# A change to a kernel

A Trainium2 kernel in raw Bass. Each change is traced through the code before it is run; then its result is given, and at the end why.

## The inputs

From the reference program:

~~~python
kernel_name = 'mk_gnn_resnorm_d1_gnn_r16_466f2a'
~~~

The reference program's inputs, by name, type and shape:

~~~text
x: float32 [3125, 128]
src: int32 [100000]
dst: int32 [100000]
edge_type_5: int32 [100000]
L0_gnn_W_Q: float32 [5, 8, 128, 16]
L0_gnn_W_K: float32 [5, 8, 128, 16]
L0_gnn_W_V: float32 [5, 8, 128, 16]
L0_gnn_attn_bias: float32 [5, 8]
L0_gnn_out_proj_w: float32 [128, 128]
L0_gnn_out_proj_b: float32 [128]
L0_gnn_ln_gamma: float32 [128]
L0_gnn_ln_beta: float32 [128]
~~~

## The kernel

This version passes the check below. Parts that the changes do not touch are left out, as marked.

~~~python
import concourse.bass as bass
from concourse import mybir
from contextlib import ExitStack
from dataclasses import dataclass, field
N = 3125
E = 100000
R = 5
H = 8
D = 16
C = 128
NB = 25
NQ = 196
HQ = 100
NQP = 2 * HQ
NT = 4 * NQ
KEYS = N * R
DUP_ROW = KEYS + 128
ROWS = 16128
QW = C + H
AW = C + H
NEG = -1.0e9
FAR = -1.0e30
LOW = -1.0e38
TINY = 2.0 ** -100
EPS = 1e-5
SPAN = 24
SLOTS = 64
KR = 15
OR = 3
AR = 4
MR = 3
PUT_M = range(1, 64)
LOGS = 63
PF = 3
POOL = 12160
COUNT = 21
STG = 4
G = 3
STREAM = 66
NW = STREAM
LASTW = NW - 1
QW512 = 512
GH = G * R * H
MROW = 641
# ... lines 45 to 48 left out
ALU = mybir.AluOpType
ACT = mybir.ActivationFunctionType
AX = mybir.AxisListType
def low_block(q):
    return max(16 * q - 30, 0) // 128
def last_block(q):
    return min((16 * q + 58) // 128, NB - 1)
def turn_of(m):
    if m < 192:
        return m // G, m % G
    if m < NQ:
        return 64 + (m - 192) // 2, (m - 192) % 2
    return STREAM, m - NQ
def quad_of(m):
    i, g = turn_of(m)
    return STREAM * g + i
def home(m):
    if m in (1, 2):
        return KR + m - 1
    if m >= NQ:
        return KR + m - NQ
    return m % KR
FIRST_Q = (0, 8, 16, 17)
def need(b):
    return min(m for m in range(NQ) if low_block(quad_of(m)) <= b <= last_block(quad_of(m)))
LATER_Q = sorted((b for b in range(NB) if b not in FIRST_Q), key=need)
QSTEPS = 7
HALVES = {0: 0, 3: 1}
for _n, _b in enumerate(LATER_Q):
    assert QSTEPS * _n + 6 <= need(_b) - 2, (_n, _b, need(_b))
def query_loads(s):
    def step(m):
        blocks = range(low_block(quad_of(m)), last_block(quad_of(m)) + 1)
        return max([m - 3] + [QSTEPS * LATER_Q.index(b) + 6 for b in blocks if b in LATER_Q])
    return [m for m in range(3, NQ) if step(m) == s]
class Region:
    def __init__(self, ap):
        self.ap = ap
        self.off = 0
# ... lines 88 to 101 left out
def counts(steps):
    n, at = 0, {}
    for name, times in steps:
        n += times
        at[name] = n
    return at
END = 193
FRONT = [*range(192), 192, 194, 196, 193, 195, 197]
IN_RING = 183
EARLY_HOT, FREE_HOT, KEPT_HOT = 183, 187, 191
BY_POOL = range(183, 192)
LATE = 19
LATE_ROOTS = [(4, 1), (5, 1), (6, 1), (4, 2), (5, 2), (6, 2), (7, 1), (8, 1), (9, 1), (7, 2), (8, 2), (9, 2)]
def root_count(g, k):
    return 2 * g + k if g < 4 else 9 + LATE_ROOTS.index((g, k))
VSET = counts([
# ... lines 118 to 126 left out
def steps_of(bound):
    runs, q = [], 0
    while q < NQ:
        end = q
        while end < NQ and bound(end) == bound(q):
            end += 1
        runs.append((q, end, bound(q)))
        q = end
    return runs
LIMITS = [steps_of(lambda q: 128 * (last_block(q) + 1) - 26), steps_of(lambda q: 128 * low_block(q))]
PSET = counts([("id0", 1), ("id", 1), ("pid", 1), ("io32", 1), ("io5", 1), ("ones", 1),
               ("lims", len(LIMITS[0]) + len(LIMITS[1]))])
PIECES = ((0, 2), (2, 6), (6, 13), (13, NB))
X_IN = {4: 0, 8: 1, 12: 2, 16: 3, 20: 4}
X_ADD = {s + 6: k for s, k in X_IN.items()}
def runs(i, lo, hi, shift, size, *more):
    at = [t for t in range(lo + 1, hi) if (512 * i + t + shift) % size == 0 or t in more]
    ends = [lo, *at, hi]
    return list(zip(ends, ends[1:]))
def reach(i, kind):
    lo, hi = {"forward": (0, 512), "backward": (-64, 512), "shift": (-64, 448),
              "total": (-128, 448), "weigh": (-128, 384)}[kind]
    if i == 0:
        lo = 0
    if i == LASTW:
        hi = 576
    return lo, hi
RING = 2048
def forward_runs(i):
    return runs(i, *reach(i, "forward"), 0, 1024, 512)
def backward_runs(i):
    return runs(i, *reach(i, "backward"), 0, RING, 512)[::-1]
def shift_runs(i):
    return runs(i, *reach(i, "shift"), 0, 512)
def sum_runs(i):
    return runs(i, *reach(i, "shift"), 64, RING, 512)
def total_runs(i):
    return runs(i, *reach(i, "total"), 64, RING, 512)[::-1]
def norm_runs(i):
    return runs(i, *reach(i, "weigh"), 64, RING)
def weigh_runs(i):
    return runs(i, *reach(i, "weigh"), 0, RING)
FORWARD = counts([(i, len(forward_runs(i))) for i in range(NW)])
BACKWARD = counts([(i, len(backward_runs(i))) for i in range(NW)])
SHIFT = counts([(i, len(shift_runs(i))) for i in range(NW)])
SUM = counts([(i, len(sum_runs(i))) for i in range(NW)])
TOTAL = counts([(i, len(total_runs(i))) for i in range(NW)])
NORM = counts([(i, len(norm_runs(i))) for i in range(NW)])
WEIGH = counts([(i, len(weigh_runs(i))) for i in range(NW)])
# ... lines 176 to 189 left out
SIZES = (5, 5, 5, 4, 1, 1, 1, 1, 1, 1)
LAST_FRONTS = {186: 195, 187: 196, 188: 196, 189: 197, 190: 197, 191: 197,
               192: 199, 193: 199, 194: 200, 195: 200, 196: 201, 197: 201}
def collected_in(t):
    return t + 2 if t % 3 == 2 else t + 1
def added_in(t):
    return (collected_in(t) + 2) // 3 * 3
# ... lines 197 to 210 left out
        last = max(f for f in range(NQ + 2) if low_block(quad_of(f)) <= d <= last_block(quad_of(f)))
# ... lines 212 to 232 left out
def build(nc, x_t, x_b, w_kv, w_q, w_o, params, edges, natural, firsts, out):
    ctx = ExitStack()
    with ctx:
        def sb(name, shape, dt=F32):
            return ctx.enter_context(nc.sbuf_tensor(name, shape, dt))
        def ps(name, shape, dt=F32):
            return ctx.enter_context(nc.psum_tensor(name, shape, dt))
        def sem(name):
            return ctx.enter_context(nc.semaphore(name))
        def sems(name, n):
            return [sem(f"{name}{k}") for k in range(n)]
        KV = nc.dram_tensor("KVtab", [NB * 640, 2 * C], F32).ap()
        QT = nc.dram_tensor("Qtab", [NB * 640, QW], F32).ap()
        QF = nc.dram_tensor("Qfast", [NB * 640, C], F32).ap()
        MX = nc.dram_tensor("MXtab", [ROWS, H], F32).ap()
        ACC = nc.dram_tensor("ACCtab", [ROWS, AW], F32).ap()
        RK = nc.dram_tensor("Ktab", [NQP, 512], BF16).ap()
        MT = nc.dram_tensor("Mtab", [NQP, 2 * MROW], BF16).ap()
# ... lines 251 to 253 left out
        wq = sb("wq", [128, R, C])
# ... lines 255 to 266 left out
        ident = sb("ident", [128, 128])
# ... lines 268 to 274 left out
        pp = [ps(f"pp{i}", [128, 512]) for i in range(4)]
        LT = ps("LT", [128, 1536])
        pp += [LT[:, 0:512], LT[:, 512:1024], ps("pp6", [128, 512]), LT[:, 1024:1536]]
        put = LT[0:GH, 512:1536].bitcast(BF16).rearrange("p (e k) -> p e k", k=2)
        LW = LT[:, 1184:1472].rearrange("p (i j g h) -> p i j g h", i=3, j=4, g=G)
# ... lines 280 to 283 left out
        W = early.take([2, R, C])
# ... lines 285 to 300 left out
        spare = Region(hb.rearrange("p m c -> p (m c)"))
# ... lines 302 to 321 left out
        L = room.take([NT * H])
# ... lines 323 to 330 left out
        GX = room.take([H, 128])
        gmx = room.take([H])
        ex = room.take([H])
        EV = room.take([AW])
# ... lines 335 to 372 left out
        LX = sb("LX", [128, 4, G, H])
        LM = sb("LM", [128, 2, 4 * G, R, H])
# ... lines 375 to 403 left out
        q_expanded, q_times_k, logit = sem("q_expanded"), sem("q_times_k"), sem("logit")
# ... lines 405 to 409 left out
        attn, nodes, weighed, collected, added = (
            sem("attn"), sem("nodes"), sem("weighed"), sem("collected"), sem("added"))
        late_x, weights_kept, pool_weighed = sem("late_x"), sem("weights_kept"), sem("pool_weighed")
        projected, resid, mean1 = sem("projected"), sem("resid"), sem("mean1")
# ... lines 414 to 419 left out
        def group(o):
            return [g for g, members in enumerate(plan.groups) if o in members][0]
        def quads_until(i):
            return len([m for m in range(NQ) if turn_of(m)[0] <= i])
        def collected_until(s):
            return sum(len(v) for k, v in plan.fronts.items() if collected_in(k) <= s)
        def added_until(s):
            return sum(len(v) for k, v in plan.fronts.items() if added_in(k) <= s)
        def parts(ap):
            return ap.rearrange("p (r c) -> p r c", c=C)
        def lift(e, b, to, w, r0, r1):
            return e.matmul(to, xT[:, b * 128:(b + 1) * 128],
                            w[:, r0:r1, :].rearrange("p r c -> p (r c)"), start=True, stop=True)
        def way(e):
            e.wait_ge(vset, VSET["flag"])
            reg = e.alloc_register("way")
            e.reg_load(reg, flag[0:1, 0:1])
            return e.snap(reg, min_val=0, max_val=1)
        def window(e, regs, table, k, scale, last):
            base = k - k % 8
            n = min(8, last - base)
            if k % 8 == 0:
                e.load(regs[:n], table[0:1, base:base + n])
            return e.snap(regs[k % 8], min_val=0, max_val=(N - 1) * scale)
        def at_ring(buf, i, lo, hi, shift):
            p = (512 * i + lo + shift) % RING
            return buf[:, p:p + hi - lo]
        def turned_at(i, lo, hi):
            return LT[0:GH, lo:hi] if lo >= 0 else carry[:, 64 + lo:64 + hi]
        def mask_at(i, kind, lo, hi, shift):
            if lo >= 512:
                i, lo, hi = i + 1, lo - 512, hi - 512
            return mk[:, i % MR, 128 + shift + lo:128 + shift + hi, 1 - kind]
        def bank_of(n):
            if n == 66:
                return pp[3][:, 96:192]
            return pp[{64: 2, 65: 3}.get(n, 6)][:, 0:96]
        def backward_mask(i, lo, hi):
            if i in PUT_M:
                return put[:, 128 + lo:128 + hi, 1]
            return mask_at(i, 0, lo, hi, 1)
        def sum_mask(i, lo, hi):
            if i in PUT_M:
                return put[:, 127 + lo:127 + hi, 0]
            return mask_at(i, 1, lo, hi, 0)
        def total_mask(i, lo, hi):
            if i in PUT_M:
                return put[:, 128 + lo:128 + hi, 0]
            return mask_at(i, 1, lo, hi, 1)
        def threefold(f):
            if f < END - 12:
                k, bank = (f + 2) % 3, pp[0]
            elif f < END - 10:
                k, bank = f - END + 12, pp[1]
            else:
                k, bank = (f - END + 10) % 3, pp[(f - END + 10) // 3 % 2]
            return bank[:, 0:288].rearrange("p (r k n) -> p r k n", r=3, k=3)[:, :, k, :]
        def sums_at(f):
            return threefold(f)[:, 0, :]
        def project_at(o):
            if o < LATE:
                k = plan.done[step_of[o]].index(o)
                return pp[0][:, 128 * (k + 3):128 * (k + 4)]
            return {19: pp[7][:, 0:128], 20: pp[5][:, 0:128], 21: pp[5][:, 128:256],
                    22: pp[7][:, 128:256], 23: pp[7][:, 256:384], 24: pp[5][:, 256:384]}[o]
        def hot_at(f):
            if f < EARLY_HOT:
                return ohn[:, f % AR, :, :]
            return ohp[:, f - EARLY_HOT, :, :] if f < KEPT_HOT else ohl[:, f - KEPT_HOT, :, :]
        def mark_nodes(e, f, numbers):
            q = quad_of(FRONT[f])
            return e.tensor_tensor(hot_at(f), reln[:, 4 * q:4 * q + 4, None].broadcast_to([128, 4, 32]),
                                   numbers[:, None, :].broadcast_to([128, 4, 32]), ALU.is_equal)
        def weighed_at(f):
            if f >= IN_RING:
                return kv[:, home(FRONT[f]), :, 0:C]
            return av[:, f % AR, :].rearrange("p (j c) -> p j c", j=4)
        def late_features(o):
            return stc[:, o - LATE, :] if o - LATE < R else xqT[:, 0, :]
        def kept_weights(i):
            return av[:, 0, 96 * (i - 61):96 * (i - 60)]
        def weigh_quad(e, f, weights):
            m = FRONT[f]
            g = turn_of(m)[1]
            return e.tensor_tensor(
                weighed_at(f).rearrange("p j (h d) -> p j h d", d=D),
                kv[:, home(m), :, C:2 * C].rearrange("p j (h d) -> p j h d", d=D),
                weights[:, 32 * g:32 * g + 32].rearrange("p (j h) -> p j h", j=4)[:, :, :, None].broadcast_to(
                    [128, 4, H, D]), ALU.mult)
# ... lines 509 to 536 left out
        def table_stored(e):
            for k in range(STG):
                e.wait_ge(kv_stored[k], 16 * len(range(k, NB, STG)))
        def early_made(e):
            e.wait_ge(vset, VSET["eb 3"])
        def queries_stored(e):
            for n in range(len(FIRST_Q)):
                e.wait_ge(qf_stored[n], 16)
        def sync_general(e):
            e.dma_start(xs.rearrange("p b c -> p (b c)"), x_b).then_inc(xb_in[0], 16)
            e.wait_ge(g_fill, 2)
            e.dma_start(MX.rearrange("(p r) c -> p r c", p=128),
                        fillm[:, None, :].broadcast_to([128, ROWS // 128, H])).then_inc(tab_filled, 16)
            e.dma_start(ACC.rearrange("(p r) c -> p r c", p=128),
                        filla[:, None, :].broadcast_to([128, ROWS // 128, AW])).then_inc(tab_filled, 16)
            for b in range(NB):
                e.wait_ge(q_packed, b + 1)
# ... lines 554 to 572 left out
            def load_keys(m):
                if m == 0:
                    e.wait_ge(rk_stored, 2 * 16)
                if m >= 3:
                    e.wait_ge(keys_dist, m - 2)
                q = quad_of(m)
                e.dma_start(rkb[:, m % 3, :], RK[q:q + 1, :].partition_broadcast(128)).then_inc(rk_in[m % 3], 16)
            def load_q(m):
                q = quad_of(m)
                for b in range(low_block(q), last_block(q) + 1):
                    if b in FIRST_Q:
                        e.wait_ge(qf_stored[FIRST_Q.index(b)], 16)
                    else:
                        n = LATER_Q.index(b)
                        e.wait_ge(tq_stored[n % 2], 16 * (n // 2 + 1))
                if m >= 3:
                    e.wait_ge(q_expanded, m - 2)
                e.dma_start(qwin[:, m % 3, :],
                            QF[bass.ds(window(e, kq, kbm, m, R, NQ), 128), :]).then_inc(qwin_in[m % 3], 16)
            def load_x(n):
                if n >= 2:
                    e.wait_ge(qsum, 2 * (n - 2) + 2)
                b = LATER_Q[n]
                e.dma_start(xqT[:, n % 2, :], x_t[:, b * 128:(b + 1) * 128]).then_inc(xq_in[n % 2], 16)
            def load_masks(i):
                if i == 0:
                    e.wait_ge(mt_stored, 2 * 16)
                if i >= MR:
                    e.wait_ge(full_sum, TOTAL[i - MR])
                for g in range(G):
                    q = STREAM * g + i
                    e.dma_start(mk[g * R * H:(g + 1) * R * H, i % MR, :, :].rearrange("p e k -> p (e k)"),
                                MT[q:q + 1, :].partition_broadcast(R * H)).then_inc(mask_in[i % MR], 16)
            def put_early(n):
                e.wait_ge(vset, VSET[f"eb {n}"])
                q = FIRST_Q[n]
                e.dma_start(QF[q * 640:(q + 1) * 640, :].rearrange("(p r) c -> p (r c)", r=R),
                            eqb[:, n, :, :].rearrange("p r c -> p (r c)")).then_inc(qf_stored[n], 16)
# ... lines 611 to 648 left out
        def sync(e):
            sync_setup(e)
            with e.If(way(e)):
                sync_general(e)
            with e.Else():
                sync_fast(e)
                queries_stored(e)
            table_stored(e)
            e.wait_ge(rk_stored, 2 * 16)
            e.wait_ge(mt_stored, 2 * 16)
            e.wait_ge(clamp_in, G * 16)
        def scalar_setup(e):
            for k, (lo, hi) in enumerate(PIECES):
                e.dma_start(xT[:, lo * 128:hi * 128], x_t[:, lo * 128:hi * 128]).then_inc(xT_in[k], 16)
            e.dma_start(wq.rearrange("p r c -> p (r c)"), w_q).then_inc(qw_in, 16)
            e.dma_start(small[:, :], params.partition_broadcast(128)).then_inc(small_in, 16)
            e.dma_start(woT[:, :], w_o).then_inc(small_in, 16)
# ... lines 666 to 689 left out
        def scalar_fast(e):
# ... lines 691 to 717 left out
            def exp_shift(i):
                lo, hi = reach(i, "shift")
                e.wait_ge(below, SHIFT[i])
                if i >= 1:
                    e.wait_ge(run_sum, SUM[i - 1])
                e.activation(Et[:, 0:hi - lo], at_ring(Xb, i, lo, hi, 64), ACT.Exp, scale=-1.0).then_inc(exped, 1)
            def keep_turned(i):
                e.wait_ge(below, SHIFT[i])
                e.activation(carry[:, :], LT[0:GH, 448:512], ACT.Copy).then_inc(carried, 1)
            def put_masks(i):
                e.wait_ge(mask_in[i % MR], 48 * (i // MR + 1))
                e.wait_ge(full_sum, TOTAL[i - 1])
                for lo, hi in ((0, 512), (512, 640)):
                    if lo:
                        e.wait_ge(spread_out, i + 1)
                    e.activation(LT[0:GH, 512 + lo:512 + hi],
                                 mk[:, i % MR, 1 + lo:1 + hi, :].rearrange("p e k -> p (e k)").bitcast(F32),
                                 ACT.Copy).then_inc(masks_put, 1)
            def log_total(i):
                lo, hi = reach(i, "weigh")
                e.wait_ge(full_sum, TOTAL[i])
                to = Tt[:, 0:hi - lo]
                if i < LOGS:
                    e.wait_ge(below, SHIFT[i])
                    e.wait_ge(carried, i + 1)
                    to = logs[:, 0:hi - lo]
                e.activation(to, Tt[:, 0:hi - lo], ACT.Ln, bias=tiny[0:GH, 0:1]).then_inc(logged, 1)
            def exp_weigh(i):
                lo, hi = reach(i, "weigh")
                e.wait_ge(normed, NORM[i])
                for a, b in weigh_runs(i):
                    if i >= 4:
                        e.wait_ge(attn, i - 3)
                    e.activation(at_ring(Wb, i, a, b, 0), Yt[:, a - lo:b - lo], ACT.Exp, scale=-1.0).then_inc(weight, 1)
            def root(g, k):
                lo, hi = plan.groups[g][0], plan.groups[g][-1] + 1
                y = sd[:, k - 1, lo % 10:(hi - 1) % 10 + 1]
                if k == 1:
                    e.wait_ge(mean1, 2 * hi)
                else:
                    e.wait_ge(mean2, hi)
                e.activation(y, mv[:, k - 1, lo % 10:(hi - 1) % 10 + 1, 1], ACT.Ln, bias=epst[:, 0:1]).then_inc(root_log, 1)
                e.wait_ge(root_log, root_count(g, k))
                e.activation(y, y, ACT.Exp, scale=-0.5).then_inc(root_done, 1)
# ... lines 762 to 783 left out
            def keep_weights(i):
                e.wait_ge(attn, i + 1)
                e.wait_ge(collected, IN_RING - 2)
                e.activation(kept_weights(i), bank_of(i), ACT.Copy).then_inc(weights_kept, 1)
            keys(NQ - 1)
            keep_weights(61)
# ... lines 790 to 804 left out
        def scalar(e):
            scalar_setup(e)
            with e.If(way(e)):
                scalar_general(e)
            with e.Else():
                scalar_fast(e)
        def vector_setup(e):
# ... lines 812 to 844 left out
            e.wait_ge(qw_in, 16)
            e.tensor_scalar(wq[:, :, :], wq[:, :, :], 0.25, None, ALU.mult).then_inc(vset, 1)
            e.wait_ge(edges_in, 3 * 16)
            e.scalar_tensor_tensor(kvi[:, :], est[:, 1, 0:NT], 5.0, est[:, 2, 0:NT], ALU.mult, ALU.add).then_inc(vset, 1)
            e.scalar_tensor_tensor(keyf[:, :], est[:, 0, 0:NT], 5.0, est[:, 2, 0:NT], ALU.mult, ALU.add).then_inc(vset, 1)
            e.tensor_tensor(reln[:, :].rearrange("p (q j) -> p q j", j=4),
                            est[:, 0, 0:4 * G * STREAM].rearrange("p (q j) -> p q j", j=4),
                            n0f[:, 0:G * STREAM, None].broadcast_to([128, G * STREAM, 4]), ALU.subtract).then_inc(vset, 1)
            e.wait_ge(vset, VSET["reln"])
            e.wait_ge(pset, PSET["io32"])
# ... lines 855 to 898 left out
            def early_queries(n):
                e.wait_ge(q_lift, n + 1)
                e.tensor_copy(eqb[:, n, 0:4, :], parts(pp[6 + n % 2][:, :])).then_inc(vset, 1)
                e.wait_ge(q4_lift, n + 1)
                e.tensor_copy(eqb[:, n, 4, :], pp[5 - n % 2][:, 0:C]).then_inc(vset, 1)
            for n in range(len(FIRST_Q)):
                early_queries(n)
        def vector_general(e):
# ... lines 907 to 923 left out
            with e.Fori(0, NT) as i:
# ... lines 925 to 955 left out
                e.tensor_tensor(GX[:, 0:4, :], LB0[:, :].rearrange("p (h j) -> p h j", h=4),
                                ne[:, None, :].broadcast_to([128, 4, 128]), ALU.add).then_inc(ga_vec, 1)
                e.tensor_tensor(GX[:, 4:8, :], LB1[:, :].rearrange("p (h j) -> p h j", h=4),
                                ne[:, None, :].broadcast_to([128, 4, 128]), ALU.add).then_inc(ga_vec, 1)
                e.wait_ge(ga_vec, i * 21 + 19)
                e.tensor_reduce(gmx[:, :], GX[:, :, :], AX.X, ALU.max).then_inc(ga_vec, 1)
# ... lines 962 to 964 left out
            with e.Fori(0, NT) as i:
# ... lines 966 to 975 left out
                e.tensor_tensor(
                    EV[:, 0:C].rearrange("p (h d) -> p h d", d=D), gkv[:, C:2 * C].rearrange("p (h d) -> p h d", d=D),
                    EV[:, C:AW, None].broadcast_to([128, H, D]), ALU.mult).then_inc(gb_vec, 1)
                e.wait_ge(gb_mm, i * 2 + 2)
                e.tensor_tensor(up[:, :], ga[:, :], TT, ALU.add).then_inc(gb_vec, 1)
                e.wait_ge(acc_put, i * 16 + 16)
            for b in range(NB):
# ... lines 983 to 987 left out
                for r in range(R):
                    e.tensor_tensor(
                        ca[:, r, 0:C].rearrange("p (h d) -> p h d", d=D), ca[:, r, 0:C].rearrange("p (h d) -> p h d", d=D),
                        cs[:, r, :, None].broadcast_to([128, H, D]), ALU.mult).then_inc(gc_vec, 1)
                e.wait_ge(gc_vec, 9 * b + 7)
                e.tensor_reduce(cg[:, :], ca[:, :, 0:C].rearrange("p r c -> p c r"), AX.X, ALU.add).then_inc(gc_vec, 1)
# ... lines 994 to 1024 left out
        def vector_fast(e):
            n0 = [e.alloc_register(f"n0{m}") for m in range(8)]
            last_n0 = [e.alloc_register(f"ln{m}") for m in range(NQ + 2 - 192)]
            def first_node(m):
                if m < 192:
                    return window(e, n0, n0m, m, 1, NQ + 2)
                return e.snap(last_n0[m - 192], min_val=0, max_val=N - 1)
            def add(f):
                m = FRONT[f]
                lo, hi = (1, 32) if m in (1, 2) else (0, 1) if m >= NQ else (0, 32)
                to = aggT[:, bass.ds(first_node(m), 32)][:, lo:hi]
                if f:
                    e.wait_ge(added, f)
                e.tensor_tensor(to, to, sums_at(f)[:, lo:hi], ALU.add).then_inc(added, 1)
            def residual(o):
                if o >= 10:
                    e.wait_ge(n2_done, o - 9)
                    e.wait_ge(out_put[o % 10], 16 * (o // 10))
                e.tensor_tensor(hb[:, o % 10, :], project_at(o), xs[:, plan.order[o], :], ALU.add).then_inc(resid, 1)
            def bias(k):
                e.wait_ge(xb_in[k], 16)
                e.tensor_tensor(xs[:, 5 * k:5 * k + 5, :], xs[:, 5 * k:5 * k + 5, :],
                                bob[:, None, :].broadcast_to([128, 5, C]), ALU.add).then_inc(x_ready, 1)
            def shift(i):
                base = reach(i, "backward")[0]
                e.wait_ge(full_max, BACKWARD[i])
                if i >= 1:
                    e.wait_ge(carried, i)
                if i >= 2:
                    e.wait_ge(normed, NORM[i - 2])
                for a, b in shift_runs(i):
                    e.scalar_tensor_tensor(at_ring(Xb, i, a, b, 64), Mt[:, a - base:b - base], clamp[:, 0:1],
                                           turned_at(i, a, b), ALU.max, ALU.subtract).then_inc(below, 1)
            def total(i):
                base = reach(i, "total")[0]
                e.wait_ge(run_sum, SUM[i])
                if i >= 1:
                    e.wait_ge(normed, NORM[i - 1])
                for k, (a, b) in enumerate(total_runs(i)):
                    if k:
                        e.wait_ge(full_sum, (TOTAL[i - 1] if i else 0) + k)
                    e.tensor_tensor_scan(
                        Tt[:, a - base:b - base][:, ::-1], total_mask(i, a, b)[:, ::-1],
                        at_ring(Sb, i, a, b, 64)[:, ::-1], 0.0 if k == 0 else Tt[:, b - base:b - base + 1],
                        ALU.mult, ALU.max).then_inc(full_sum, 1)
            def times_key(m):
                e.wait_ge(q_expanded, m + 1)
                e.wait_ge(kv_in[m % 6], 64 * (m // 6 + 1))
                if m >= 1:
                    e.wait_ge(logit, m)
                e.tensor_tensor(
                    prod[:, :].rearrange("p (j c) -> p j c", j=4),
                    pp[2 + m % 2][:, :].rearrange("p (j c) -> p j c", j=4),
                    kv[:, home(m), :, 0:C], ALU.mult).then_inc(q_times_k, 1)
            def logits(m):
                i, g = turn_of(m)
                e.wait_ge(q_times_k, m + 1)
                if i >= 3:
                    e.wait_ge(spread_out, i - 2)
                if i == 3:
                    e.wait_ge(kept, 1)
                if m == 0:
                    e.wait_ge(node32_put, 1)
                e.tensor_reduce(LW[:, i % 3, :, g, :], prod[:, :].rearrange("p (j h d) -> p j h d", j=4, d=D),
                                AX.X, ALU.add).then_inc(logit, 1)
            def one_hot(f):
                if f >= AR:
                    e.wait_ge(collected, f - AR + 1)
                mark_nodes(e, f, node32).then_inc(nodes, 1)
            def by_type(i, w, n):
                e.tensor_tensor(
                    LM[:, i % 2, :, :, :],
                    w.rearrange("p j g h -> p (j g) h")[:, :, None, :].broadcast_to([128, 12, R, H]),
                    pen[:, n, :, :, :].rearrange("p j g r -> p (j g) r")[:, :, :, None].broadcast_to([128, 12, R, H]),
                    ALU.add).then_inc(spread_out, 1)
            def masked(i):
                e.wait_ge(logit, quads_until(i))
                if i >= 2:
                    e.wait_ge(turned, i - 1)
                by_type(i, LW[:, i % 3, :, :, :], i)
                if i == 0:
                    e.tensor_copy(LX[:, :, 0:2, :], LW[:, 0, :, 1:3, :]).then_inc(kept, 1)
            def masked_again():
                e.wait_ge(kept, 1)
                e.wait_ge(turned, LASTW)
                by_type(LASTW + 1, LX, NW)
            def weigh(f):
                m = FRONT[f]
                i, g = turn_of(m)
                e.wait_ge(attn, i + 1 if i < LASTW else NW + 1)
                if f < IN_RING:
                    if f >= AR:
                        e.wait_ge(collected, f - AR + 1)
                else:
                    e.wait_ge(logit, min(m + 1, NQ))
                weigh_quad(e, f, bank_of(i)).then_inc(weighed, 1)
            def norm_sum(i):
                base = reach(i, "weigh")[0]
                e.wait_ge(logged, i + 1)
                if i >= 1:
                    e.wait_ge(weight, WEIGH[i - 1])
                ln = logs if i < LOGS else Tt
                for a, b in norm_runs(i):
                    e.tensor_tensor(Yt[:, a - base:b - base], at_ring(Xb, i, a, b, 64), ln[:, a - base:b - base],
                                    ALU.add).then_inc(normed, 1)
# ... lines 1130 to 1156 left out
            def sums(i):
                base = reach(i, "shift")[0]
                e.wait_ge(exped, i + 1)
                if i >= 3:
                    e.wait_ge(full_sum, TOTAL[i - 3])
                for k, (a, b) in enumerate(sum_runs(i)):
                    if i or k:
                        e.wait_ge(run_sum, (SUM[i - 1] if i else 0) + k)
                    e.tensor_tensor_scan(
                        at_ring(Sb, i, a, b, 64), sum_mask(i, a, b), Et[:, a - base:b - base],
                        at_ring(Sb, i, a - 1, a, 64) if i or k else 0.0, ALU.mult, ALU.add).then_inc(run_sum, 1)
            def first_stats(o):
                e.wait_ge(resid, o + 1)
                if o:
                    e.wait_ge(mean1, 2 * o)
                e.bn_stats(st[:, 0, :], hb[:, o % 10, :]).then_inc(mean1, 1)
                e.wait_ge(mean1, 2 * o + 1)
                e.bn_aggr(mv[:, 0, o % 10, :], st[:, 0, :]).then_inc(mean1, 1)
            def scaled(o):
                y = hb[:, o % 10, :]
                e.wait_ge(root_done, root_count(group(o), 1))
                e.scalar_tensor_tensor(y, y, mv[:, 0, o % 10, 0:1], gab[:, :], ALU.subtract, ALU.mult).then_inc(n1_done, 1)
            def with_features(o):
                y = hb[:, o % 10, :]
                e.wait_ge(n1_done, o + 1)
                x = xs[:, plan.order[o], :]
                if o >= LATE:
                    e.wait_ge(late_x, o - LATE + 1)
                    x = late_features(o)
                e.scalar_tensor_tensor(y, y, sd[:, 0, o % 10:o % 10 + 1], x, ALU.mult, ALU.add).then_inc(g1_done, 1)
            def with_beta(o):
                y = hb[:, o % 10, :]
                e.wait_ge(g1_done, o + 1)
                e.tensor_tensor(y, y, beb2[:, :], ALU.add).then_inc(g2_done, 1)
            def second_stats(o):
                if o < LATE:
                    e.wait_ge(g2_done, o + 1)
                else:
                    e.wait_ge(g1_done, o + 1)
                if o:
                    e.wait_ge(mean2, o)
                e.bn_stats(st[:, 1, :], hb[:, o % 10, :]).then_inc(stat2, 1)
            def second_mean(o):
                e.wait_ge(stat2, o + 1)
                e.bn_aggr(mv[:, 1, o % 10, :], st[:, 1, :]).then_inc(mean2, 1)
            def result(o):
                m = o % 10
                e.wait_ge(root_done, root_count(group(o), 2))
                e.tensor_scalar(hb[:, m, :], hb[:, m, :], mv[:, 1, m, 0:1], sd[:, 1, m:m + 1], ALU.subtract,
                                ALU.mult).then_inc(n2_done, 1)
            for s in range(END):
# ... lines 1208 to 1233 left out
                if s % 3 == 0 and added_until(s):
                    if projects_until(s):
                        e.wait_ge(projected, projects_until(s))
                    e.wait_ge(collected, added_until(s))
                    for f in range(added_until(s - 1), added_until(s)):
                        add(f)
# ... lines 1240 to 1275 left out
            masked_again()
            e.wait_ge(collected, 183)
            add(181)
            add(182)
            norm_sum(64)
            forward(65)
            e.wait_ge(collected, 186)
            add(183)
            backward(65)
            shift(65)
            add(184)
            add(185)
            sums(65)
            total(65)
            e.wait_ge(collected, 189)
            add(186)
            add(187)
            add(188)
            norm_sum(65)
            e.wait_ge(collected, 192)
            add(189)
            add(190)
            add(191)
            e.wait_ge(projected, 20)
            residual(19)
            first_stats(19)
            e.wait_ge(projected, 22)
            residual(20)
            residual(21)
            scaled(19)
            first_stats(20)
            weigh(192)
            scaled(20)
            with_features(19)
            first_stats(21)
            with_features(20)
            weigh(193)
            second_stats(19)
            second_mean(19)
            scaled(21)
            with_features(21)
            weigh(194)
            second_stats(20)
            second_mean(20)
            second_stats(21)
            second_mean(21)
            weigh(195)
            result(19)
            result(20)
            result(21)
            weigh(196)
            weigh(197)
            e.wait_ge(collected, 195)
            add(192)
            add(193)
            add(194)
            e.wait_ge(projected, 24)
            residual(22)
            first_stats(22)
            residual(23)
            first_stats(23)
            scaled(22)
            with_features(22)
            e.wait_ge(collected, 198)
            add(195)
            add(196)
            add(197)
            scaled(23)
            with_features(23)
            e.wait_ge(projected, 25)
            residual(24)
            first_stats(24)
            second_stats(22)
            second_mean(22)
            second_stats(23)
            second_mean(23)
            scaled(24)
            with_features(24)
            result(22)
            second_stats(24)
            second_mean(24)
            result(23)
            result(24)
        def vector(e):
            vector_setup(e)
            with e.If(way(e)):
                vector_general(e)
            with e.Else():
                vector_fast(e)
        def gpsimd_setup(e):
            e.memset(ident[:, :], 0.0).then_inc(pset, 1)
            e.wait_ge(pset, PSET["id0"])
            e.affine_select(out=ident[:, :], in_=ident[:, :], compare_op=ALU.not_equal, fill=1.0, base=0,
                            pattern=[[-1, 128]], channel_multiplier=1).then_inc(pset, 1)
            e.iota(pid[:, :], [[0, 1]], base=0, channel_multiplier=1,
                   allow_small_or_imprecise_dtypes=True).then_inc(pset, 1)
            e.iota(io32[:, :], [[1, 32]], base=0, channel_multiplier=0,
                   allow_small_or_imprecise_dtypes=True).then_inc(pset, 1)
            e.iota(io5[:, :], [[1, R]], base=0, channel_multiplier=0,
                   allow_small_or_imprecise_dtypes=True).then_inc(pset, 1)
            e.memset(ones[:, :], 1.0).then_inc(pset, 1)
            for k in range(2):
# ... lines 1378 to 1406 left out
        def gpsimd_fast(e):
            def weigh(f):
                i = turn_of(f)[0]
                e.wait_ge(weights_kept, i - 60)
                e.wait_ge(logit, FRONT[f] + 1)
                weigh_quad(e, f, kept_weights(i)).then_inc(pool_weighed, 1)
            for m in range(NQ):
# ... lines 1414 to 1419 left out
                if m >= KR:
                    e.wait_ge(weighed, m - KR + 1)
                    e.wait_ge(q_times_k, m - KR + 1)
                if m >= 6:
                    e.wait_ge(kv_in[m % 6], 64 * (m // 6))
# ... lines 1425 to 1438 left out
        def gpsimd(e):
            gpsimd_setup(e)
            with e.If(way(e)):
                gpsimd_general(e)
            with e.Else():
                gpsimd_fast(e)
        def projects_until(s):
            return sum(len(v) for k, v in plan.done.items() if k <= s)
        def tensor_setup(e):
# ... lines 1448 to 1452 left out
            for b in range(NB):
# ... lines 1454 to 1468 left out
                if b == COUNT:
                    e.wait_ge(vset, VSET["v3r"])
                    e.wait_ge(pset, PSET["ones"])
                    e.matmul(pp[7][0:1, 256:260], ones[0:HQ, :], viol[:, :], start=True, stop=True).then_inc(counted, 1)
            e.wait_ge(vset, VSET["tot"])
            for n, q in enumerate(FIRST_Q):
                if n >= 2:
                    e.wait_ge(vset, VSET[f"eb {n - 2}"])
                lift(e, q, pp[6 + n % 2][:, :], wq, 0, 4).then_inc(q_lift, 1)
                if n < 2:
                    e.wait_ge(r4_packed, NB - 1 + n)
                lift(e, q, pp[5 - n % 2][:, 0:C], wq, 4, 5).then_inc(q4_lift, 1)
        def tensor_general(e):
            KR_, LB0, LB1, TT = pp[0][:, 0:128], pp[1], pp[2], pp[3][:, 0:AW]
# ... lines 1483 to 1485 left out
            for b in range(NB):
                if b >= 2:
                    e.wait_ge(q_packed, b - 1)
                lift(e, b, pp[b % 2][:, :], wq, 0, 4).then_inc(qg_lift, 1)
                if b >= 2:
                    e.wait_ge(q4_packed, b - 1)
                lift(e, b, pp[2 + b % 2][:, 0:C], wq, 4, 5).then_inc(qg4_lift, 1)
            e.wait_ge(q_packed, NB)
            e.wait_ge(q4_packed, NB)
            with e.Fori(0, NT) as i:
                e.wait_ge(ga_vec, i * 21 + 1)
                e.matmul(KR_, gkc[:, 0:1].broadcast_to([128, 128]), ident[:, :], start=True, stop=True).then_inc(ga_mm, 1)
                e.wait_ge(ga_vec, i * 21 + 16)
                for h in range(H):
                    last = e.matmul((LB0, LB1)[h // 4][:, (h % 4) * 128:(h % 4 + 1) * 128],
                                    lg[:, h:h + 1].broadcast_to([128, 128]), ident[:, :], start=True, stop=True)
                last.then_inc(ga_mm, 1)
            with e.Fori(0, NT) as i:
                e.wait_ge(gb_vec, i * 8 + 1)
                e.matmul(KR_, gkc[:, 0:1].broadcast_to([128, 128]), ident[:, :], start=True, stop=True).then_inc(gb_mm, 1)
                e.wait_ge(gb_vec, i * 8 + 7)
                e.matmul(TT, eq[:, :], EV[:, :], start=True, stop=True).then_inc(gb_mm, 1)
            for b in range(NB):
                e.wait_ge(gc_vec, 9 * b + 8)
                e.transpose(pp[4][:, 0:128], cg[:, :], ident[:, :]).then_inc(gc_turn, 1)
            e.wait_ge(gc_vec, 9 * NB)
            e.wait_ge(small_in, 2 * 16)
            for b in range(NB):
                e.wait_ge(gf_vec, 1 + (13 * (b - 1) + 1 if b else 0))
                e.matmul(pp[6][:, 0:128], aggT[:, b * 128:(b + 1) * 128], woT[:, :], start=True,
                         stop=True).then_inc(gf_mm, 1)
        def tensor_fast(e):
            def queries(m):
                e.wait_ge(onehot, m + 1)
                e.wait_ge(qwin_in[m % 3], 16 * (m // 3 + 1))
                if m >= 2:
                    e.wait_ge(q_times_k, m - 1)
                for j in range(4):
                    last = e.matmul(pp[2 + m % 2][:, j * C:(j + 1) * C], ohr[:, m % OR, j * C:(j + 1) * C],
                                    qwin[:, m % 3, :], start=True, stop=True)
                last.then_inc(q_expanded, 1)
            def turn(i, n):
                first = 512 * (i - min(i, LASTW))
                to = LT[0:GH, first:first + 4 * n].rearrange("p (n j) -> p n j", j=4)
                e.wait_ge(spread_out, i + 1)
                if i >= 1:
                    e.wait_ge(below, SHIFT[min(i, LASTW) - 1])
                    e.wait_ge(carried, min(i, LASTW))
                    e.wait_ge(normed, NORM[min(i, LOGS) - 1])
                if i > LASTW:
                    e.wait_ge(full_sum, TOTAL[PUT_M[-1]])
                for j in range(4):
                    last = e.transpose(to[:, :, j],
                                       LM[0:n, i % 2, :, :, :].rearrange("p a r h -> p (a r h)")[:, j * GH:(j + 1) * GH],
                                       ident[0:n, 0:n])
                last.then_inc(turned, 1)
            def back(n):
                e.wait_ge(weight, WEIGH[min(n + 1, LASTW)])
                if n == 0:
                    e.wait_ge(vset, VSET["eb 3"])
                elif n in (62, 63):
                    e.wait_ge(weights_kept, n - 61)
                elif n == 64:
                    e.wait_ge(q_times_k, NQ - 1)
                elif n >= 65:
                    e.wait_ge(q_times_k, NQ)
                else:
                    e.wait_ge(weighed, quads_until(n - 1))
                r = 4 if n < 64 else 1
                to = (pp[6][:, 0:384] if n < 64 else bank_of(n)).rearrange("p (r g j h) -> p r g j h", r=r, g=G, j=4)
                p = 512 * n % RING
                m = 128 if n < 66 else 16
                for j in range(4):
                    last = e.matmul(to[0:m, :, :, j, :],
                                    Wb[:, p:p + 4 * m].rearrange("p (n j) -> p n j", j=4)[:, :, j],
                                    sel[:, None, :, :].broadcast_to([GH, r, G, H]), start=True, stop=True)
                last.then_inc(attn, 1)
            def collect(f):
                if f in BY_POOL:
                    e.wait_ge(pool_weighed, f - BY_POOL[0] + 1)
                else:
                    e.wait_ge(weighed, f + 1 if f < BY_POOL[0] else f + 1 - len(BY_POOL))
                if f < EARLY_HOT:
                    e.wait_ge(nodes, f + 1)
                else:
                    e.wait_ge(vset, VSET["ohp"])
                n = 32 if FRONT[f] < NQ else 4
                for j in range(4):
                    last = e.matmul(threefold(f)[:, :, 0:n], weighed_at(f)[:, j, :],
                                    hot_at(f)[:, j, None, 0:n].broadcast_to([128, 3, n]),
                                    start=(j == 0), stop=(j == 3))
                last.then_inc(collected, 1)
            def project(o):
                b = plan.order[o]
                e.matmul(project_at(o), aggT[:, b * 128:(b + 1) * 128], woT[:, :], start=True,
                         stop=True).then_inc(projected, 1)
            def make_q(n, half):
                r0, r1 = (0, 4) if half == 0 else (4, R)
                if n or half:
                    e.wait_ge(qcut, 2 * n + half)
                if half == 0:
                    e.wait_ge(xq_in[n % 2], 16 * (n // 2 + 1))
                e.matmul(pp[1][:, 0:(r1 - r0) * C], xqT[:, n % 2, :], wq[:, r0:r1, :].rearrange("p r c -> p (r c)"),
                         start=True, stop=True).then_inc(qsum, 1)
            e.wait_ge(k_packed, NB)
            e.wait_ge(v_packed, NB)
            e.wait_ge(r4_packed, NB)
            e.wait_ge(small_in, 2 * 16)
            queries(0)
            for s in range(END):
                queries(s + 1)
                if s % 3 == 1 and added_until(s):
                    e.wait_ge(added, added_until(s))
                    if projects_until(s - 1):
                        e.wait_ge(resid, projects_until(s - 1))
                for d in plan.done.get(s, []):
                    project(d)
                for f in range(collected_until(s - 1), collected_until(s)):
                    collect(f)
                n, part = divmod(s, QSTEPS)
                if part in HALVES and n < len(LATER_Q):
                    make_q(n, HALVES[part])
                if s in plan.turn:
                    turn(plan.turn[s], 128)
                for i in plan.back.get(s, []):
                    back(i)
            e.wait_ge(qcut, 2 * len(LATER_Q))
            collect(181)
            queries(194)
            turn(64, 128)
            queries(195)
            collect(182)
            e.wait_ge(added, 181)
            collect(183)
            back(62)
            collect(184)
            collect(185)
            turn(65, 128)
            turn(66, 16)
            e.wait_ge(added, 183)
            collect(186)
            back(63)
            collect(187)
            collect(188)
            e.wait_ge(added, 186)
            collect(189)
            collect(190)
            collect(191)
            e.wait_ge(added, 189)
            e.wait_ge(full_sum, TOTAL[63])
            e.wait_ge(spread_out, NW + 1)
            e.wait_ge(nodes, EARLY_HOT)
            project(19)
            e.wait_ge(added, 192)
            e.wait_ge(below, SHIFT[LASTW])
            project(20)
            project(21)
            back(64)
            back(65)
            back(66)
            collect(192)
            collect(193)
            collect(194)
            collect(195)
            e.wait_ge(added, 195)
            e.wait_ge(resid, 20)
            project(22)
            project(23)
            collect(196)
            collect(197)
            e.wait_ge(added, 198)
            e.wait_ge(resid, 22)
            project(24)
        def tensor(e):
            tensor_setup(e)
            with e.If(way(e)):
                tensor_general(e)
            with e.Else():
                tensor_fast(e)
        block = ctx.enter_context(nc.Block())
        block.sync(sync)
# ... lines 1667 to 1670 left out
def edge_tiles(a, fill):
    import numpy as np
    full = np.full(NQP * 512, fill, np.int32)
    full[:E] = a
    return full.reshape(NQP, 128, 4).transpose(1, 0, 2).reshape(128, 4 * NQP)
def quad_rows(a, lead, tail, head, fill):
    import numpy as np
    full = np.full(lead + NQP * 512 + tail, fill, np.int32)
    full[:lead] = head
    full[lead:lead + E] = a
    n = lead + 512 + tail
    rows = full[(np.arange(NQP) * 512)[:, None] + np.arange(n)[None, :]]
    return rows.reshape(2, HQ, n).transpose(1, 0, 2).reshape(HQ, 2 * n)
def kernel(**inputs):
# ... lines 1685 to 1687 left out
    def by_tile(a):
        return a.reshape(HQ, 2, 128, 4).transpose(0, 1, 3, 2).reshape(HQ, 1024)
    def by_type(w):
        return np.ascontiguousarray(inputs[w]).transpose(2, 0, 1, 3).reshape(C, R * C)
# ... lines 1692 to 1711 left out
    args = [nc.dram_tensor(n, a.shape, mybir.dt.from_np(a.dtype), kind="ExternalInput").ap() for n, a in arrays.items()]
    args.append(nc.dram_tensor("out_0", (N, C), F32, kind="ExternalOutput").ap())
# ... lines 1714 to 1717 left out
~~~

## The check

Each version is built for the chip and then run in the instruction-level simulator with its race detector on. The run must end, and the outputs must be finite and agree with the reference within bounds. A version can fail by a data race, a semaphore race, a deadlock, NaN or inf, wrong values, a read of memory that it has not written, or a refusal by the build. The simulator fills memory that was never written with NaN and refuses most reads of bytes that still belong to an earlier tile. The race detector takes semaphore waits and drains, with what follows from them, as order. Queue order serves between TensorE's matmuls and transposes, except in the row-tile case below; on another engine it does not order a compute instruction's write after an earlier compute instruction's read, whatever the distance. It also counts as data races, when nothing orders them, two engines on one PSUM bank and 32-partition quadrant, reads included; two matmuls from different row tiles of one tiling mode into one bank and quadrant; and two Pool instructions in which different Q7 cores both read or both write the same 16 partitions, the cores being counted from each operand's start partition. A wait on an engine's compute instruction covers its earlier compute instructions. Most reads of SBUF or PSUM bytes last written under another tensor's name are refused, padding included.

## Change 1, to the kernel above

~~~diff
--- before.py
+++ after.py
@@ -466,16 +466,16 @@
             if i in PUT_M:
                 return put[:, 128 + lo:128 + hi, 0]
             return mask_at(i, 1, lo, hi, 1)
-        def threefold(f):
+        def fourfold(f):
             if f < END - 12:
                 k, bank = (f + 2) % 3, pp[0]
             elif f < END - 10:
                 k, bank = f - END + 12, pp[1]
             else:
                 k, bank = (f - END + 10) % 3, pp[(f - END + 10) // 3 % 2]
-            return bank[:, 0:288].rearrange("p (r k n) -> p r k n", r=3, k=3)[:, :, k, :]
+            return bank[:, 0:384].rearrange("p (r k n) -> p r k n", r=4, k=3)[:, :, k, :]
         def sums_at(f):
-            return threefold(f)[:, 0, :]
+            return fourfold(f)[:, 0, :]
         def project_at(o):
             if o < LATE:
                 k = plan.done[step_of[o]].index(o)
@@ -1302,44 +1302,44 @@
             e.wait_ge(projected, 22)
             residual(20)
             residual(21)
+            weigh(192)
+            weigh(193)
+            weigh(194)
+            weigh(195)
             scaled(19)
             first_stats(20)
-            weigh(192)
+            first_stats(21)
+            with_features(19)
+            e.wait_ge(collected, 195)
+            add(192)
+            add(193)
+            add(194)
+            weigh(196)
+            weigh(197)
             scaled(20)
-            with_features(19)
-            first_stats(21)
             with_features(20)
-            weigh(193)
             second_stats(19)
             second_mean(19)
             scaled(21)
             with_features(21)
-            weigh(194)
-            second_stats(20)
-            second_mean(20)
-            second_stats(21)
-            second_mean(21)
-            weigh(195)
-            result(19)
-            result(20)
-            result(21)
-            weigh(196)
-            weigh(197)
-            e.wait_ge(collected, 195)
-            add(192)
-            add(193)
-            add(194)
             e.wait_ge(projected, 24)
             residual(22)
             first_stats(22)
             residual(23)
             first_stats(23)
-            scaled(22)
-            with_features(22)
+            second_stats(20)
+            second_mean(20)
+            second_stats(21)
+            second_mean(21)
+            result(19)
             e.wait_ge(collected, 198)
             add(195)
             add(196)
             add(197)
+            result(20)
+            result(21)
+            scaled(22)
+            with_features(22)
             scaled(23)
             with_features(23)
             e.wait_ge(projected, 25)
@@ -1551,8 +1551,9 @@
                     e.wait_ge(q_times_k, NQ)
                 else:
                     e.wait_ge(weighed, quads_until(n - 1))
-                r = 4 if n < 64 else 1
-                to = (pp[6][:, 0:384] if n < 64 else bank_of(n)).rearrange("p (r g j h) -> p r g j h", r=r, g=G, j=4)
+                r = 4 if n < 66 else 1
+                bank = {64: pp[2], 65: pp[3]}.get(n, pp[6])
+                to = (bank[:, 0:384] if n < 66 else bank_of(n)).rearrange("p (r g j h) -> p r g j h", r=r, g=G, j=4)
                 p = 512 * n % RING
                 m = 128 if n < 66 else 16
                 for j in range(4):
@@ -1571,14 +1572,18 @@
                     e.wait_ge(vset, VSET["ohp"])
                 n = 32 if FRONT[f] < NQ else 4
                 for j in range(4):
-                    last = e.matmul(threefold(f)[:, :, 0:n], weighed_at(f)[:, j, :],
-                                    hot_at(f)[:, j, None, 0:n].broadcast_to([128, 3, n]),
+                    last = e.matmul(fourfold(f)[:, :, 0:n], weighed_at(f)[:, j, :],
+                                    hot_at(f)[:, j, None, 0:n].broadcast_to([128, 4, n]),
                                     start=(j == 0), stop=(j == 3))
                 last.then_inc(collected, 1)
             def project(o):
                 b = plan.order[o]
                 e.matmul(project_at(o), aggT[:, b * 128:(b + 1) * 128], woT[:, :], start=True,
                          stop=True).then_inc(projected, 1)
+            def spare(times):
+                e.wait_ge(q_times_k, NQ - 1)
+                for _ in range(times):
+                    e.matmul(pp[2][:, :], ident[:, :], wq[:, 0:4, :].rearrange("p r c -> p (r c)"), start=True, stop=True)
             def make_q(n, half):
                 r0, r1 = (0, 4) if half == 0 else (4, R)
                 if n or half:
@@ -1635,7 +1640,9 @@
             e.wait_ge(full_sum, TOTAL[63])
             e.wait_ge(spread_out, NW + 1)
             e.wait_ge(nodes, EARLY_HOT)
+            spare(1)
             project(19)
+            spare(2)
             e.wait_ge(added, 192)
             e.wait_ge(below, SHIFT[LASTW])
             project(20)
~~~

### Trace

1. Hunks in order.
 - `threefold` becomes `fourfold`: a window of 384 PSUM columns instead of 288, in pp[0] or pp[1], r=4.
 - The vector tail is reordered: weigh(192..197), add(192..197), scaled, with_features, both stats and result. Semaphores are weighed, added, mean1, n1_done, g1_done, stat2, mean2, n2_done, resid.
 - `back`: n=64 and 65 now write 0:384 of pp[2] and pp[3] with r=4; n=66 stays on `bank_of(66)`.
 - `collect`: four copies instead of three.
 - New `spare(times)`: matmuls into pp[2], reading ident and wq, waiting on q_times_k.
 - Two calls to it, around project(19).

2. Shapes of `fourfold`. 4·3·32 = 384 columns; slot k takes columns 96r+32k..+32. The moving operand is [128, 4, 32], 128 columns, and for FRONT[f] ≥ 196 it is [128, 4, 4], 16 columns. Output `fourfold(f)[:, :, 0:n]` has the same shape and stays in one 2 KiB bank. `sums_at` reads r=0, columns 32k..32k+32, as before.

3. Do columns 288:384 collide with a projection? `pp[0][:, 128 * (k + 3):128 * (k + 4)]` begins at 384 for k=0, so the windows abut. In pp[1] the other user is make_q, over the whole 0:512; f=181 is collected after `e.wait_ge(qcut, 2 * len(LATER_Q))`. The bank is the same before and after, so bank-level ordering rests on the same waits: f=183..185 pp[0], 186..188 pp[1], 189..191 pp[0], 192..194 pp[1], 195..197 pp[0].

4. Accumulation flags. The Trainium skill's PSUM page says that a first matmul clears the written bits of the whole bank. Each collect runs j=0..3 complete before the next collect begins on the same queue, so no open group loses its bits; finished data stays.

5. `back` by hand. n=0: `bank` is pp[6], 4·3·4·8 = 384 columns, as before. n=64: pp[2] columns 0:384, guarded by q_times_k ≥ 195. n=65: pp[3] columns 0:384, guarded by q_times_k ≥ 196. times_key(194) reads pp[2], times_key(195) reads pp[3]; both are covered. r=0 is columns 0:96, exactly `bank_of(64)` and `bank_of(65)`.

6. Does back(65) harm the data for 66? It writes pp[3] columns 96:192, where `bank_of(66)` lies. back(66) comes later on TensorE and writes partitions 0:16 there with start=True. The skill says matmuls complete in program order, so 66's values stand last. Partitions 16..127 of that window now hold weights of 65 instead of query values. weigh(194) multiplies them in, and only column 0 of the sums is used (`lo, hi = (0, 1)`). Row 66's turn has 16 partitions, 64 edges, so the one-hot column for the first node must be zero beyond that for the earlier contents as well; the new contents are finite weights. This closes.

7. Reads of pp[2] and pp[3] while written? FRONT[192..197] = 192, 194, 196, 193, 195, 197, turns 64, 65, 66, 64, 65, 66. weigh(192) and weigh(195) wait attn 65; the other four wait NW+1 = 67. While weigh(192) reads pp[2], TensorE writes pp[3] only. pp[3] is read only after back(66). No bank is shared at one time.

8. `spare`. It writes pp[2] in full after q_times_k ≥ 195, so times_key(194) has read it; queries(195) uses pp[3]. Later back(64) overwrites 0:384 on the same queue, and nobody reads spare's product. Operands are ident [128,128] stationary and wq [128,512] moving, a legal 512 columns. ident also serves the late transposes; wq was read by make_q through s ≈ 143. Lines 255 to 266 and parts of the buffer list are left out, so no printed line shows a later writer of wq. The local def named spare shadows the Region `spare` only inside tensor_fast, which is printed whole and does not use the Region.

9. Can spare's wait hang? All times_key calls stand before `masked_again()` in the vector queue, since the printed tail after it has none. TensorE has just passed `e.wait_ge(spread_out, NW + 1)`, 67, which only masked_again's increment completes. So 195 is already reached.

10. Vector tail against TensorE. After residual(21), weigh(192) needs back(64), which needs weight WEIGH[65], hence ScalarE's exp_weigh(65) and norm_sum(65). norm_sum(65) is earlier in the vector queue. ScalarE's order there is left out. A root(5,1) queued ahead of exp_weigh(65) would need first_stats(20), now after weigh(192). The printed lines show no such order, and the old list likewise made weigh(192) follow scaled(19), hence root(4,1), whose first_stats(19) still precedes. No hang is shown.

11. Continue. weigh(192..195) lets collect(192..195) run. Vector waits collected 195 and adds 192..194, giving added 195. Then weigh(196), weigh(197). TensorE passes added 195 and resid 20, does project(22), project(23), collect(196), collect(197). Vector waits projected 24, then collected 198, adds 195..197; project(24) follows added 198 and resid 22; residual(24) waits 25. No cycle.

12. Roots. Their order is (4,1),(5,1),(6,1),(4,2),(5,2),(6,2),(7,1),(8,1),(9,1),(7,2),(8,2),(9,2). first_stats(19), (20), (21) precede scaled(20), which needs root(5,1). second_mean(19), (20), (21) precede result(19..21). scaled(22) needs (7,1), behind (6,2), whose mean2 ≥ 22 is already supplied. result(22) needs (7,2), behind (9,1), and so first_stats(24) and second_mean(22), which precede it. All satisfiable.

13. Shared scratch. `st[:, 0, :]` is guarded by mean1 ≥ 2o, and first_stats keeps the order 19..24. `st[:, 1, :]` is guarded by mean2 ≥ o, order 19..24. second_stats(19) after with_features(20) waits g1_done 20, an in-order count. hb slots 9, 0, 1, 2, 3, 4 differ, so delaying result(19..21) past residual(22) overlaps nothing; residual(22) waits n2_done 13.

14. PSUM in the tail. residual(22), (23) read pp[7]; TensorE may then be on pp[0] or, after added 198, on pp[5]. residual(20), (21) on pp[5] are covered by resid 22. add(192..194) reads pp[1] while collect(195) writes pp[0]. aggT: add(192) follows the wait on projected 22, and add(195) follows collected 198, which lies behind project(23) on the queue. Clean.

15. kv overwrites. Early weighs write key halves only after `logit` ≥ min(m+1, 196), and times_key is covered by that. The weighed count rises in f order, 192 to 197, as collect expects.

16. Weighing. No fault is found. The riskiest new access is spare's write of pp[2], closed by `e.wait_ge(q_times_k, NQ - 1)`; the remaining doubt is ScalarE's left-out order around exp_weigh(65) and any alias of wq. The forecast is a pass.

Verdict before the run: it passes the check (chance of passing: 86 in 100).

### Result

The version passed the check. It also gave the right result on a Trainium2 chip.

## Why change 1 passed

A near version failed with a data race:

~~~text
PsumBankConflict: PSUM bank conflict (core 0): PE WRITE(LT) and the earlier DVE READ(LT) both use PSUM bank 6, partitions 0-31, and nothing orders them: the earlier instruction is DVE instruction #1773 and engine PE is only synchronized with DVE instructions through #1772.
Prior Instruction I-13670 : DVE TensorTensor wait:S[out_put9]>=16 out=[dt.float32@hb_set+1152:[[1280, 128], [1, 128]]] in=[dt.float32@LT_set+1024:[[1536, 128], [1, 128]], dt.float32@xs_set+2944:[[3200, 128], [1, 128]]] op=AluOpType.add  update:S[resid]++1
[cut]
~~~

From that version to this one:

~~~diff
--- before.py
+++ after.py
@@ -1553,5 +1553,5 @@
                     e.wait_ge(weighed, quads_until(n - 1))
                 r = 4 if n < 66 else 1
-                bank = {64: pp[2], 65: pp[7]}.get(n, pp[6])
+                bank = {64: pp[2], 65: pp[3]}.get(n, pp[6])
                 to = (bank[:, 0:384] if n < 66 else bank_of(n)).rearrange("p (r g j h) -> p r g j h", r=r, g=G, j=4)
                 p = 512 * n % RING
~~~

The riskiest place is the bank that the widened `back(65)` writes. TensorE reaches it after `e.wait_ge(added, 192)`, which `add(191)` meets just before `residual(19)` in the VectorE code.

The near version put 65 in pp[7], columns 1024:1536 of `LT`. There `residual(19)` reads `project_at(19)`. The message fits: `out_put9` at 16 and `hb` offset 1152 = 9·128 give o = 19, and `LT` offset 1024 is pp[7]. The write is not named; the changed line makes it likely `back(65)`. Order reaches only #1772, likely `add(191)`. `e.wait_ge(resid, 20)` stands later, before `project(22)`.

This version writes pp[3], a separate PSUM tensor. Its last VectorE reader before that is `times_key(195)`, and `e.wait_ge(q_times_k, NQ)` waits for all 196 of those. The weights' readers use `bank_of(65)`, also pp[3], and wait for attn 67. In the near version they would have looked in pp[3] for weights put in pp[7]; that consequence is not run.

The deciding rule is the PSUM page's, and the message applies it: two engines may not touch one bank and quadrant unordered, reads included. The passing run and the chip run agree with this.

The trace in hindsight. The forecast was right. Step 5 decided it: pp[2] and pp[3] are released by q_times_k at 195 and 196. Step 7 adds that readers wait for attn 65 or 67. Recounted: 384 columns, weighed 184 to 187 for `weigh(192)` to `weigh(195)`, `residual(22)` on n2_done 13, last make_q at s = 143. Step 14 left out `residual(19)` on pp[7] against `project(22)`; resid 20 closes it. Step 6 rested on a guess that the one-hot is zero past row 66's edges, step 10 on ScalarE's left-out order, step 8 on wq's left-out neighbours. The run shows no hang and no wrong values from these on its inputs.

To carry over. When a widened matmul output is given a PSUM bank, find the last access of that bank, read or write, by each other engine and check that a wait before the write covers that very access, and that the readers of the result name the same bank.
